# A change to a kernel

A Trainium2 kernel in raw Bass. Each change is traced through the code before it is run; then its result is given, and at the end why.

## The inputs

From the reference program:

~~~python
kernel_name = 'mk_decoder_preln_d1_seqx_r8_17dff2'
~~~

The reference program's inputs, by name, type and shape:

~~~text
x: float32 [8, 128, 512]
ctx_4096: float32 [8, 128, 512]
L0_attn_Wq: float32 [512, 4096]
L0_attn_Wk: float32 [512, 1024]
L0_attn_Wv: float32 [512, 1024]
L0_attn_Wo: float32 [4096, 512]
L0_xattn_Wq: float32 [128, 128]
L0_xattn_bq: float32 [128]
L0_xattn_Wk: float32 [128, 128]
L0_xattn_bk: float32 [128]
L0_xattn_Wv: float32 [128, 128]
L0_xattn_bv: float32 [128]
L0_xattn_proj_k: float32 [512, 32]
L0_xattn_proj_v: float32 [512, 32]
L0_xattn_Wm: float32 [128, 128]
L0_xattn_bm: float32 [128]
L0_ffn_A_w: float32 [512, 512]
L0_ffn_B_w: float32 [512, 512]
L0_ffn_Wq_w: float32 [16, 512]
L0_ffn_keys: float32 [64, 16]
~~~

## The kernel

This version passes the check below. Parts that the changes do not touch are left out, as marked.

~~~python
import concourse.bass as bass
import numpy as np
from concourse import mybir
from contextlib import ExitStack
F32 = mybir.dt.float32
F32R = mybir.dt.float32r
BF16 = mybir.dt.bfloat16
ALU = mybir.AluOpType
ACT = mybir.ActivationFunctionType
AX = mybir.AxisListType
P = 128
B = 8
HID = 512
C = HID // P
KVH = 8
GRP = 4
H = KVH * GRP
D = 128
WIN = 64
BLK = 32
NB = P // BLK
SPAN = WIN + BLK
LW = [BLK * (i + 1) for i in range(NB)]
LO = [sum(LW[:i]) for i in range(NB)]
LT = sum(LW)
HALF = B // 2
N = KVH * B
NQ = N // HALF
VR = 3
THETA = 10000.0
GATE_NORM = 16.0
EPS = 1e-5
BIG = 1e30
XH, XK = 16, 32
XD = P // XH
XJ = XH * XK // P
NT = HID // P
E_NUM, RANK, TOP_K, RDIM = 64, 8, 16, 16
SCALING = 2.0
K_ID, K_COS, K_SIN, K_MS, K_ML = 0, P, 2 * P, 3 * P, 3 * P + NB * SPAN
K_AB = K_ML + HID
K_ALL = K_AB + P + LT
# ... lines 43 to 69 left out
XG = XH // XJ
R_HM, R_GM = 0, XH
R_WQ = R_GM + XG
R_WK, R_WV, R_WM, R_B = R_WQ + P, R_WQ + 2 * P, R_WQ + 3 * P, R_WQ + 4 * P
R_ALL = R_B + 4
BY_HEAD = np.arange(P).reshape(XD, XH).T.reshape(P)
def head_masks():
    head = np.arange(P)[:, None] // XD
    return np.concatenate([head == np.arange(XH)[None, :], head % XG == np.arange(XG)[None, :]], 1).astype(np.float32)
# ... lines 79 to 93 left out
UNITS = weight_units()
SLOTS = 4
NUMBER = {u[:3]: i for i, u in enumerate(UNITS)}
LOADS = [2 if u[0] == "kv" else 1 for u in UNITS]
def landed(u):
    return 16 * sum(LOADS[v] for v in range(u % SLOTS, u + 1, SLOTS))
def units_at(n):
    return [i for i, u in enumerate(UNITS) if u[3] == n]
BASE = 16512
KB = 1024
def build(nc, x, consts, small, ctxT, proj, keysT, Wr, Wq, Wk, Wv, Wo, AT, BT, out):
    with ExitStack() as ctx:
        program(nc, ctx, x, consts, small, ctxT, proj, keysT, Wr, Wq, Wk, Wv, Wo, AT, BT, out)
def program(nc, ctx, x, consts, small, ctxT, proj, keysT, Wr, Wq, Wk, Wv, Wo, AT, BT, out):
    sem = lambda n: ctx.enter_context(nc.semaphore(n))
    at = lambda n, s, o, d=F32: nc.alloc_sbuf_tensor_at(n, s, d, offset=BASE + o)
    taken = [0]
    def sb(name, shape, dtype=F32):
        size = int(np.prod(shape[1:])) * (2 if dtype == BF16 else 4)
        place = taken[0]
        taken[0] += -(-size // 32) * 32
        assert BASE + taken[0] <= 229344, (name, taken[0])
        return at(name, shape, place, dtype)
# ... lines 117 to 131 left out
    xs = sb("xs", [P, B, HID])
# ... lines 133 to 175 left out
    mv2 = sb("mv2", [P, B, 2])
# ... lines 177 to 180 left out
    rs2 = sb("rs2", [P, B])
# ... lines 182 to 191 left out
    xrz = sb("xrz", [P, 2, XH])
# ... lines 193 to 201 left out
    gt = sb("gt", [P, E_NUM])
    hms = sb("hms", [P, XH])
    kvb = sb("kvb", [P, 2, XK])
    WQ, WOH = 32 * KB, 64 * KB
    FIN = 148 * KB
# ... lines 207 to 213 left out
    h2 = at("h2", [P, 2, HID], 0)
    qx = at("qx", [P, 2, HID], 4 * KB)
    ex = at("ex", [P, 3, XH, XK], 8 * KB)
    xo = at("xo", [P, HID], 14 * KB)
    pxT = at("pxT", [P, 2, XJ, HID], 16 * KB)
    kbd = at("kbd", [P, 2, XH, XK], WOH)
    vbd = at("vbd", [P, XG, XK], WOH + 4 * KB)
    h3 = at("h3", [P, HID], WOH + 6 * KB)
    vbT = at("vbT", [P, 2, P], WOH + 8 * KB)
    h3T = at("h3T", [P, C, P], WOH + 12 * KB)
    zg = at("zg", [P, HID], WOH + 14 * KB)
    h3T_hi, h3T_lo, zgT_hi, zgT_lo = (at(n, [P, C, P], 96 * KB + 2 * KB * i, F32R)
                                      for i, n in enumerate(("h3T_hi", "h3T_lo", "zgT_hi", "zgT_lo")))
    fin = at("fin", [P, 2, HID], FIN)
    ident = cst[:, K_ID:K_ID + P]
    mask_w = cst[:, K_MS:K_MS + NB * SPAN]
    mask_l = cst[:, K_ML:K_ML + HID]
    wqT, wkT, wvT, wmT = (cs[:, o:o + P] for o in (R_WQ, R_WK, R_WV, R_WM))
    bq, bk, bv, bm = (cs[:, R_B + i:R_B + i + 1] for i in range(4))
    hmask = cs[:, R_HM:R_HM + XH]
    gmask = cs[:, R_GM:R_GM + XG]
    bank = [ctx.enter_context(nc.psum_tensor(f"bank{i}", [P, HID], F32)) for i in range(8)]
    Qp, TQ, TE, Sp, Lp, PO, Wp, Kp = bank
    h_banks = [Sp, Lp, TQ, TE]
    b_query, b_mix, b_route, b_z = Qp, PO, Kp, Wp
# ... lines 239 to 328 left out
    vbT_ps = sem("vbT_ps")
    vbT_ok = sem("vbT_ok")
    moments2 = sem("moments2")
    ve2_ok = sem("ve2_ok")
    ln2_ok = sem("ln2_ok")
    y2_ok = sem("y2_ok")
    newton2 = sem("newton2")
    rs2_ok = sem("rs2_ok")
    h2_ok = sem("h2_ok")
    qx_ps = sem("qx_ps")
    qx_ok = sem("qx_ok")
    xs_ps = sem("xs_ps")
    xmax_ok = sem("xmax_ok")
    xsub_ok = sem("xsub_ok")
    xexp_ok = sem("xexp_ok")
    xsum_ok = sem("xsum_ok")
    xrz_ok = sem("xrz_ok")
    xn_ok = sem("xn_ok")
    xt_ps = sem("xt_ps")
# ... lines 348 to 360 left out
    h3T_lo_ok = sem("h3T_lo_ok")
    router_ok = sem("router_ok")
    rs_ps = sem("rs_ps")
    sc_ok = sem("sc_ok")
    marks = sem("marks")
    nt_ok = sem("nt_ok")
    es_ok = sem("es_ok")
    gate_steps = sem("gate_steps")
    z_ps = sem("z_ps")
    zg_ok = sem("zg_ok")
    zT_ps = sem("zT_ps")
    zT_ok = sem("zT_ok")
    zT_lo_ok = sem("zT_lo_ok")
    f_ps = sem("f_ps")
    fin_ok = sem("fin_ok")
    stored = [sem("stored0"), sem("stored1")]
    def spread(ap, n):
        return ap.unsqueeze(2).broadcast_to([ap.shape[0], ap.shape[1], n])
    def table(lo, n):
        return cst[:, lo:lo + D].unsqueeze(1).broadcast_to([P, n, D])
    def banded(to=SPAN):
        return pw[:, 0:NB * (P + BLK)].rearrange("p (i s) -> p i s", i=NB)[:, :, 0:to]
    def steps(n, lag):
        return 0 <= n - lag < N
    def quad(n, ahead):
        m = (n + ahead) // HALF
        return m if 0 <= m < NQ else None
    block = ctx.enter_context(nc.Block())
    @block.sync
    def _(sp):
# ... lines 391 to 406 left out
        for b in range(B):
            sp.dma_start(xs[:, b, :], x[b]).then_inc(x_in[b], 16)
            if b == 1:
                sp.dma_start(ident, consts[:, K_ID:K_ID + P]).then_inc(ident_in, 16)
# ... lines 411 to 433 left out
    def _(pe):
        def of_token(b):
            return [[t[:, c, b * P:(b + 1) * P] for c in range(C)] for t in (hT_hi, hT_lo)]
        def transpose_h(b):
            pe.wait_ge(h_ok, b + 1)
            if b >= HALF:
                pe.wait_ge(hT_lo_ok, b - HALF + 1)
            for c in range(C):
                mm = pe.transpose(h_banks[b % 4][:, c * P:(c + 1) * P], h[:, b % HALF, c * P:(c + 1) * P], ident)
            mm.then_inc(hT_ps, 1)
# ... lines 444 to 459 left out
        def transpose_kr(m):
            pe.wait_ge(krope_ok, m + 1)
            pe.wait_ge(v_ok, min(2 * (m + 1) + 2, 2 * NQ))
            for y in range(HALF):
                mm = pe.transpose(Kp[:, y * P:(y + 1) * P], kr[:, y, :], ident)
            mm.then_inc(krT_ps, 1)
        def transpose_ks(m):
            pe.wait_ge(knorm_ok, m + 1)
            pe.wait_ge(krT_ok, m + 1)
            for y in range(HALF):
                mm = pe.transpose(Kp[:, y * P:(y + 1) * P], ek[:, y, :], ident)
            mm.then_inc(ksT_ps, 1)
        def decays(m, y):
            if y == 0:
                pe.wait_ge(glo_ok, m + 1)
                pe.wait_ge(ksT_ok, m + 1)
            else:
                pe.wait_ge(dec_ok, HALF * m + y)
            if m == 0 and y == 0:
                pe.wait_ge(ab_ok, 1)
            pe.matmul(Kp[:, 0:P + LT], g_hi[:, y, :], ab[:, :], start=True, stop=False)
            pe.matmul(Kp[:, 0:P + LT], g_lo[:, y, :], ab[:, :], start=False, stop=True).then_inc(dec_ps, 1)
# ... lines 482 to 494 left out
        def transpose_q(n):
            pe.wait_ge(qrope_ok, n + 1)
            if n:
                pe.wait_ge(qrT_ok, n)
            for g in range(GRP):
                mm = pe.transpose(TQ[:, g * P:(g + 1) * P], qr[:, g, :], ident)
            mm.then_inc(qrT_ps, 1)
        def transpose_qe(n):
            pe.wait_ge(qnorm_ok, n + 1)
            if n:
                pe.wait_ge(qdT_ok, n)
            for g in range(GRP):
                mm = pe.transpose(TE[:, g * P:(g + 1) * P], eq[:, g, :], ident)
            mm.then_inc(qeT_ps, 1)
        def scores(n):
            b = n % B
            if n % HALF == 0:
                pe.wait_ge(krT_ok, n // HALF + 1)
            pe.wait_ge(qrT_ok, n + 1)
            if n:
                pe.wait_ge(ssub_ok, n)
            for i in range(NB):
                mm = pe.matmul(Sp[:, i * SPAN:(i + 1) * SPAN], qrT[:, i, :, :].rearrange("p h t -> p (h t)"),
                               krT[:, b, BLK * i:BLK * i + SPAN], start=True, stop=True)
            mm.then_inc(s_ps, 1)
# ... lines 520 to 530 left out
        def transpose_p(n):
            pe.wait_ge(p_ok, n + 1)
            if n:
                pe.wait_ge(ob_ok, n)
            for i in range(NB):
                mm = pe.transpose(PO[:, i * P:(i + 1) * P], pw[:, WIN + i * P:WIN + (i + 1) * P], ident)
            mm.then_inc(pT_ps, 1)
        def mix(n):
            pe.wait_ge(pT_ok, n + 1)
            pe.wait_ge(v_ok, n // 2 + 1)
            pe.matmul(PO[:, :], v[:, n % (VR * HALF), :], pT[:, :], start=True, stop=True).then_inc(o_ps, 1)
# ... lines 542 to 563 left out
        def keys_values():
            pe.wait_ge(small_in, 16)
            pe.wait_ge(cp_ok, 1)
            pe.matmul(Wp[:, 0:B * XK], wkT, cp[:, 0, :, :].rearrange("p b k -> p (b k)"), start=True, stop=True)
            pe.matmul(Wp[:, B * XK:2 * B * XK], wvT, cp[:, 1, :, :].rearrange("p b k -> p (b k)"),
                      start=True, stop=True).then_inc(kvx_ps, 1)
        def router_matrix():
            pe.wait_ge(router_in, 32)
            pe.wait_ge(kvb_ok, 2)
            for c in range(C):
                mm = pe.matmul(PO[:, c * E_NUM:(c + 1) * E_NUM], wr[:, c * P:(c + 1) * P], keys[:, :],
                               start=True, stop=True)
            mm.then_inc(router_ps, 1)
# ... lines 577 to 629 left out
            if w in (1, 2) and m_kv is not None:
                project_kv(m_kv, w - 1, 1)
            if w == 0 and m_dec is not None:
                decays(m_dec, 3)
            if steps(n, 1):
                linear_scores(n - 1)
            if w == 3 and m_turn is not None:
                decays(m_turn, 0)
        def query(b):
            pe.wait_ge(h2_ok, b + 1)
            if b >= 2:
                pe.wait_ge(vbT_ok, b - 1)
            elif b == 1:
                pe.wait_ge(qx_ok, 1)
            else:
                pe.wait_ge(q_ok, N)
            pe.matmul(b_query[:, :], wqT, h2[:, b % 2, :], start=True, stop=True).then_inc(qx_ps, 1)
        def xscores(b, i):
            t = NT * b + i
            pe.wait_ge(qx_ok, b + 1)
            pe.wait_ge(kbd_ok, b + 1)
            if t == 0:
                pe.wait_ge(qrT_ok, N)
            if t == 1:
                pe.wait_ge(qdT_ok, N)
            if t >= 2:
                pe.wait_ge(xsub_ok, t - 1)
            pe.matmul(b_scores[t % 2][:, :], qx[:, b % 2, i * P:(i + 1) * P],
                      kbd[:, b % 2, :, :].rearrange("p h k -> p (h k)"), start=True, stop=True).then_inc(xs_ps, 1)
        def xtranspose(t):
            pe.wait_ge(xn_ok, t + 1)
            if t == 0:
                pe.wait_ge(ssub_ok, N)
            if t == 1:
                pe.wait_ge(lin_ok, N)
            if t >= 2:
                pe.wait_ge(xt_ok, t - 1)
            for j in range(XJ):
                mm = pe.transpose(b_turned[t % 2][:, j * P:(j + 1) * P],
                                  ex[:, t % 3, :, :].rearrange("p h k -> p (h k)")[:, j * P:(j + 1) * P], ident)
            mm.then_inc(xt_ps, 1)
        def vtranspose(b):
            pe.wait_ge(vbd_ok, b + 1)
            pe.wait_ge(qx_ok, min(b + 2, B))
            pe.transpose(b_query[:, 0:P], vbd[:, :, :].rearrange("p h k -> p (h k)"), ident).then_inc(vbT_ps, 1)
# ... lines 675 to 685 left out
        def xout(b):
            pe.wait_ge(xo_ok, b + 1)
            pe.matmul(b_mix[:, :], wmT, xo[:, :], start=True, stop=True).then_inc(wm_ps, 1)
        def tokens(b):
            pe.wait_ge(h3_ok, b + 1)
            if b:
                pe.wait_ge(sc_ok, b)
            else:
                pe.wait_ge(dec_ok, N)
            for c in range(C):
                mm = pe.transpose(b_route[:, c * P:(c + 1) * P], h3[:, c * P:(c + 1) * P], ident)
            mm.then_inc(h3T_ps, 1)
        def router_scores(b):
            pe.wait_ge(h3T_ok, b + 1)
            for c in range(C):
                mm = pe.matmul(b_route[:, 0:E_NUM], h3T[:, c, :], router[:, c, :], start=(c == 0), stop=(c == C - 1))
            mm.then_inc(rs_ps, 1)
        def product(hi, lo, a):
            for c in range(C):
                pe.matmul(b_z[:, :], hi[:, c, :], wq_hi[a][:, c, :], start=(c == 0), stop=False)
                pe.matmul(b_z[:, :], hi[:, c, :], wq_lo[a][:, c, :], start=False, stop=False)
                mm = pe.matmul(b_z[:, :], lo[:, c, :], wq_hi[a][:, c, :], start=False, stop=(c == C - 1))
            return mm
        def down(b):
            if b:
                pe.wait_ge(fin_ok, b)
            else:
                pe.wait_ge(w_ok, NUMBER["q", KVH, C - 1] + 1)
                pe.wait_ge(x1_ok, N)
            pe.wait_ge(h3T_lo_ok, b + 1)
            product(h3T_hi, h3T_lo, 0).then_inc(z_ps, 1)
        def turn(b):
            pe.wait_ge(zg_ok, b + 1)
            for c in range(C):
                mm = pe.transpose(b_z[:, c * P:(c + 1) * P], zg[:, c * P:(c + 1) * P], ident)
            mm.then_inc(zT_ps, 1)
        def up(b):
            if b == 0:
                pe.wait_ge(bt_ok, C)
            pe.wait_ge(zT_lo_ok, b + 1)
            product(zgT_hi, zgT_lo, 1).then_inc(f_ps, 1)
        query(0)
        for s in range(B + 3):
            fa, fb = s - 2, s - 3
            attends, mixes, routes, leaves = s < B, 1 <= s <= B, 0 <= fa < B, 0 <= fb
            if attends:
                xscores(s, 0)
            if mixes:
                xtranspose(NT * s - 2)
            if s + 1 < B:
                query(s + 1)
            if leaves:
                turn(fb)
            if attends:
                xscores(s, 1)
            if mixes:
                xtranspose(NT * s - 1)
            if attends:
                vtranspose(s)
            if leaves:
                up(fb)
            if routes:
                tokens(fa)
            if attends:
                xscores(s, 2)
            if mixes:
                xmix(s - 1)
# ... lines 753 to 764 left out
    def _(act):
        act.preload_act_table_set("natural_log_exp_and_others")
        def rsqrt(g):
            of = slice(g * HALF, (g + 1) * HALF)
            act.wait_ge(var_ok, g + 1)
            act.activation(lnv[:, of], veps[:, of], ACT.Ln).then_inc(lnv_ok, 1)
            act.wait_ge(lnv_ok, g + 1)
            act.activation(rstd[:, of], lnv[:, of], ACT.Exp, scale=-0.5).then_inc(std_ok, 1)
        def hi_h(b):
            act.wait_ge(hT_ps, b + 1)
            act.activation(hT_hi[:, :, b * P:(b + 1) * P], h_banks[b % 4][:, :].rearrange("p (c t) -> p c t", c=C),
                           ACT.Copy).then_inc(hT_ok, 1)
        def hi(u):
            kind, k, c, _ = UNITS[u]
            act.wait_ge(raw_in[u % SLOTS], landed(u))
            source = raw[:, u % SLOTS, :]
            if kind == "kv":
                if k >= 1:
                    act.wait_ge(kv_ps, 4 * k)
                act.activation(wkv_hi[:, 2 * c:2 * c + 2, :], source.rearrange("p (c d) -> p c d", c=2), ACT.Copy).then_inc(hi_ok, 1)
            elif kind == "o":
                if k >= 2:
# ... lines 787 to 810 left out
        def gate_abs(m):
            act.wait_ge(kall_ok, 2 * m + 2)
            if m:
                act.wait_ge(glo_ok, m)
            act.activation(gate[:, :, :], kall[:, :, :], ACT.Abs).then_inc(gabs_ok, 1)
        def gate_exp(m):
            act.wait_ge(gabs_ok, m + 1)
            act.activation(gate[:, :, :], gate[:, :, :], ACT.Exp, scale=-1.0).then_inc(gexp_ok, 1)
        def gate_ln(m):
            act.wait_ge(gexp_ok, m + 1)
            act.activation(gate[:, :, :], gate[:, :, :], ACT.Ln, bias=1.0).then_inc(gln_ok, 1)
        def exp_k(m):
            act.wait_ge(ksub_ok, m + 1)
            act.activation(ek[:, :, :], ek[:, :, :], ACT.Exp).then_inc(kexp_ok, 1)
        def gate_hi(m):
            act.wait_ge(gate_ok, m + 1)
            if m:
                act.wait_ge(dec_ps, HALF * m)
            act.activation(g_hi[:, :, :], gate[:, :, :], ACT.Copy).then_inc(ghi_ok, 1)
        def copy_krT(m):
            act.wait_ge(krT_ps, m + 1)
            if m >= 2:
                act.wait_ge(s_ps, HALF * (m - 1))
            to = HALF * (m % 2)
            act.activation(krT[:, to:to + HALF, WIN:WIN + P], Kp[:, :].rearrange("p (y s) -> p y s", y=HALF),
                           ACT.Copy).then_inc(krT_ok, 1)
        def copy_ksT(m):
            act.wait_ge(ksT_ps, m + 1)
            if m:
                act.wait_ge(kd_ok, m)
            act.activation(ksT[:, :, :], Kp[:, :].rearrange("p (y s) -> p y s", y=HALF), ACT.Copy).then_inc(ksT_ok, 1)
        def exp_dec(m, y):
            act.wait_ge(dec_ps, HALF * m + y + 1)
            if m >= 2:
                act.wait_ge(l_ps, HALF * (m - 1))
            act.activation(dec[:, HALF * (m % 2) + y, :], Kp[:, 0:P + LT], ACT.Exp).then_inc(dec_ok, 1)
        def copy_q(n):
            act.wait_ge(q_ps, n + 1)
            if n:
                act.wait_ge(qrope_b, n)
                act.wait_ge(qmax_ok, n)
            act.activation(qs[:, :, :], Qp[:, :].rearrange("p (g d) -> p g d", g=GRP), ACT.Copy).then_inc(q_ok, 1)
        def exp_q(n):
            act.wait_ge(qmax_ok, n + 1)
            if n:
                act.wait_ge(qeT_ps, n)
                act.wait_ge(qrz_ok, n)
            for g in range(GRP):
                op = act.activation(eq[:, g, :], qs[:, g, :], ACT.Exp, bias=qmx[:, g:g + 1], accum_out=qsm[:, g:g + 1])
            op.then_inc(qexp_ok, 1)
        def copy_qrT(n):
            act.wait_ge(qrT_ps, n + 1)
            if n:
                act.wait_ge(s_ps, n)
            act.activation(qrT[:, :, :, :], TQ[:, :].rearrange("p (h i t) -> p i h t", h=GRP, i=NB),
                           ACT.Copy).then_inc(qrT_ok, 1)
        def exp_s(n):
            act.wait_ge(ssub_ok, n + 1)
            act.activation(banded(), banded(), ACT.Exp).then_inc(sexp_ok, 1)
        def copy_o(n):
            act.wait_ge(o_ps, n + 1)
            if n:
                act.wait_ge(of_ok, n)
            act.activation(ob[:, :, :].rearrange("p h (i t) -> p i h t", i=NB),
                           PO[:, :].rearrange("p (i h t) -> p i h t", i=NB, h=GRP), ACT.Copy).then_inc(ob_ok, 1)
        def widen(n):
            act.wait_ge(ob_ok, n + 1)
            if n:
                act.wait_ge(w_ps, n)
            act.activation(oF[:, :, :], ob[:, :, :], ACT.Copy).then_inc(of_ok, 1)
        def rsqrt2(g):
            of = slice(g * HALF, (g + 1) * HALF)
            act.wait_ge(ve2_ok, g + 1)
            act.activation(ln2[:, of], ve2[:, of], ACT.Ln).then_inc(ln2_ok, 1)
            act.wait_ge(ln2_ok, g + 1)
            act.activation(y2[:, of], ln2[:, of], ACT.Exp, scale=-0.5).then_inc(y2_ok, 1)
# ... lines 887 to 972 left out
        def rsqrt3(b):
            act.wait_ge(ve3_ok, b + 1)
            act.activation(ln3[:, :], ve3[:, :], ACT.Ln).then_inc(ln3_ok, 1)
            act.wait_ge(ln3_ok, b + 1)
            act.activation(y3[:, :], ln3[:, :], ACT.Exp, scale=-0.5).then_inc(y3_ok, 1)
        def copy_query(b):
            act.wait_ge(qx_ps, b + 1)
            if b >= 2:
                act.wait_ge(xs_ps, NT * (b - 1))
            act.activation(qx[:, b % 2, :], b_query[:, :], ACT.Identity, bias=bq).then_inc(qx_ok, 1)
        def xexp(t):
            act.wait_ge(xsub_ok, t + 1)
            act.activation(ex[:, t % 3, :, :], ex[:, t % 3, :, :], ACT.Exp).then_inc(xexp_ok, 1)
        def copy_xt(b, i):
            t = NT * b + i
            act.wait_ge(xt_ps, t + 1)
            if b >= 2:
                act.wait_ge(xv_ps, b - 1)
            act.activation(pxT[:, b % 2, :, i * P:(i + 1) * P], b_turned[t % 2][:, :].rearrange("p (j n) -> p j n", j=XJ),
                           ACT.Copy).then_inc(xt_ok, 1)
        def copy_vT(b):
            act.wait_ge(vbT_ps, b + 1)
            if b >= 2:
                act.wait_ge(xv_ps, b - 1)
            act.activation(vbT[:, b % 2, :], b_query[:, 0:P], ACT.Copy).then_inc(vbT_ok, 1)
        def copy_mix(b):
            act.wait_ge(xv_ps, b + 1)
            if b:
                act.wait_ge(wm_ps, b)
            act.activation(xo[:, :], b_mix[:, :], ACT.Copy).then_inc(xo_ok, 1)
        def copy_h3T(b):
            act.wait_ge(h3T_ps, b + 1)
            if b:
                act.wait_ge(z_ps, b)
                act.wait_ge(h3T_lo_ok, b)
            turned = b_route[:, :].rearrange("p (c t) -> p c t", c=C)
            act.activation(h3T_hi[:, :, :], turned, ACT.Copy)
            act.activation(h3T[:, :, :], turned, ACT.Copy).then_inc(h3T_ok, 1)
        def copy_router_scores(b):
            act.wait_ge(rs_ps, b + 1)
            if b:
                act.wait_ge(marks, 5 * b - 3)
            act.activation(sc[:, :], b_route[:, 0:E_NUM], ACT.Copy).then_inc(sc_ok, 1)
        def exp_router(b):
            act.wait_ge(nt_ok, b + 1)
            if b:
                act.wait_ge(gate_steps, 4 * b - 3)
            act.activation(esc[:, :], sc[:, :], ACT.Exp, bias=ntop[:, 0:1]).then_inc(es_ok, 1)
        def copy_zT(b):
            act.wait_ge(zT_ps, b + 1)
            if b:
                act.wait_ge(f_ps, b)
            act.activation(zgT_hi[:, :, :], b_z[:, :].rearrange("p (c t) -> p c t", c=C), ACT.Copy).then_inc(zT_ok, 1)
        copy_query(0)
        for s in range(B + 3):
            fa, fb = s - 2, s - 3
            attends, mixes, routes, leaves = s < B, 1 <= s <= B, 0 <= fa < B, 0 <= fb
            if s + 1 < B:
                copy_query(s + 1)
            if leaves:
                copy_zT(fb)
            if routes:
                rsqrt3(fa)
            if mixes:
                copy_xt(s - 1, 2)
            if attends:
                xexp(NT * s)
            if mixes:
                copy_xt(s - 1, 3)
            if attends:
                copy_vT(s)
                xexp(NT * s + 1)
            if routes:
                copy_h3T(fa)
            if attends:
                xexp(NT * s + 2)
            if mixes:
                copy_mix(s - 1)
            if routes:
                copy_router_scores(fa)
            if attends:
                copy_xt(s, 0)
            if routes:
                exp_router(fa)
            if attends:
                xexp(NT * s + 3)
            if attends:
                copy_xt(s, 1)
            if s == 0:
                for u in units_at(N):
                    hi(u)
    @block.vector
    def _(dve):
        def variances(g):
            for b in range(g * HALF, (g + 1) * HALF):
                dve.wait_ge(x_in[b], 16)
                dve.bn_stats(stats[:, b, :], xs[:, b, :]).then_inc(stats_ok, 1)
                dve.wait_ge(stats_ok, b + 1)
                dve.bn_aggr(mv[:, b, :], stats[:, b, :]).then_inc(mv_ok, 1)
            of = slice(g * HALF, (g + 1) * HALF)
            dve.wait_ge(mv_ok, HALF * g + HALF)
            dve.tensor_scalar(veps[:, of], mv[:, of, 1], EPS, None, ALU.add).then_inc(var_ok, 1)
        def normalise(g):
            of = slice(g * HALF, (g + 1) * HALF)
# ... lines 1077 to 1080 left out
            dve.wait_ge(newton_ok, 4 * g + 2)
            dve.tensor_scalar(newt[:, of], newt[:, of], -0.5, 1.5, ALU.mult, ALU.add).then_inc(newton_ok, 1)
            dve.wait_ge(newton_ok, 4 * g + 3)
            dve.tensor_tensor(rstd[:, of], rstd[:, of], newt[:, of], ALU.mult).then_inc(newton_ok, 1)
# ... lines 1085 to 1090 left out
        def lo_h(b):
            cols = slice(b * P, (b + 1) * P)
            dve.wait_ge(hT_ok, b + 1)
            dve.tensor_tensor(hT_lo[:, :, cols], h_banks[b % 4][:, :].rearrange("p (c t) -> p c t", c=C),
                              hT_hi[:, :, cols].bitcast(F32), ALU.subtract).then_inc(hT_lo_ok, 1)
        def lo(u):
            kind, k, c, _ = UNITS[u]
# ... lines 1098 to 1107 left out
        def softmax_k(m):
            dve.wait_ge(kall_ok, 2 * m + 2)
            dve.tensor_reduce(kmx[:, :], kall[:, :, :], AX.X, ALU.max).then_inc(kmax_ok, 1)
            dve.wait_ge(kmax_ok, m + 1)
            if m:
                dve.wait_ge(ksT_ps, m)
            dve.tensor_tensor(ek[:, :, :], kall[:, :, :], spread(kmx[:, :], D), ALU.subtract).then_inc(ksub_ok, 1)
        def sum_k(m):
            dve.wait_ge(kexp_ok, m + 1)
            dve.tensor_reduce(ksm[:, :], ek[:, :, :], AX.X, ALU.add).then_inc(ksum_ok, 1)
            dve.wait_ge(ksum_ok, m + 1)
            if m:
                dve.wait_ge(knorm_ok, m)
            dve.reciprocal(krz[:, :], ksm[:, :]).then_inc(krz_ok, 1)
        def gate_k(m):
            dve.wait_ge(gln_ok, m + 1)
            dve.scalar_tensor_tensor(out=gate[:, :, :], in0=kall[:, :, :], scalar=0.0, in1=gate[:, :, :], op0=ALU.min,
                                     op1=ALU.subtract).then_inc(gate_ok, 1)
        def decay_k(m):
            dve.wait_ge(dec_ok, HALF * m + HALF)
            dve.wait_ge(ksT_ok, m + 1)
            of = HALF * (m % 2)
            for i in range(NB):
                to = dec[:, of:of + HALF, P + LO[i]:P + LO[i] + LW[i]]
                op = dve.tensor_tensor(to, ksT[:, :, 0:LW[i]], to, ALU.mult)
            op.then_inc(kd_ok, 1)
        def max_q(n):
            dve.wait_ge(q_ok, n + 1)
            if n:
                dve.wait_ge(qexp_ok, n)
            dve.tensor_reduce(qmx[:, :], qs[:, :, :], AX.X, ALU.max, negate=True).then_inc(qmax_ok, 1)
        def recip_q(n):
            dve.wait_ge(qexp_ok, n + 1)
            if n:
                dve.wait_ge(qnorm_ok, n)
            dve.reciprocal(qrz[:, :], qsm[:, :]).then_inc(qrz_ok, 1)
        def decay_q(n):
            b = n % B
            dve.wait_ge(qeT_ps, n + 1)
            dve.wait_ge(dec_ok, n + 1)
            if n:
                dve.wait_ge(l_ps, n)
            dve.tensor_tensor(qdT[:, :, :].rearrange("p i (h t) -> p i h t", h=GRP),
                              TE[:, :].rearrange("p (h i t) -> p i h t", h=GRP, i=NB),
                              dec[:, b, 0:P].rearrange("p (i t) -> p i t", i=NB).unsqueeze(2)
                              .broadcast_to([P, NB, GRP, BLK]), ALU.mult).then_inc(qdT_ok, 1)
        def softmax_s(n):
            dve.wait_ge(s_ps, n + 1)
            dve.tensor_tensor(Sp[:, 0:NB * SPAN], Sp[:, 0:NB * SPAN], mask_w, ALU.add).then_inc(smask_ok, 1)
            dve.wait_ge(smask_ok, n + 1)
            keyed = Sp[:, 0:NB * SPAN].rearrange("p (i s) -> p i s", i=NB)
            dve.tensor_reduce(smx[:, :], keyed, AX.X, ALU.max).then_inc(smax_ok, 1)
            dve.wait_ge(smax_ok, n + 1)
            if n:
                dve.wait_ge(pT_ps, n)
            dve.tensor_tensor(banded(), keyed, spread(smx[:, :], SPAN), ALU.subtract).then_inc(ssub_ok, 1)
        def sum_s(n):
            dve.wait_ge(sexp_ok, n + 1)
            dve.tensor_reduce(ssm[:, :], banded(), AX.X, ALU.add).then_inc(ssum_ok, 1)
            dve.wait_ge(ssum_ok, n + 1)
            if n:
                dve.wait_ge(p_ok, n)
            dve.reciprocal(srz[:, :], ssm[:, :]).then_inc(srz_ok, 1)
        def causal(n):
            dve.wait_ge(l_ps, n + 1)
            if n:
                dve.wait_ge(pT_ok, n)
            dve.scalar_tensor_tensor(out=lT[:, :], in0=Lp[:, :], scalar=BIG, in1=mask_l, op0=ALU.min,
                                     op1=ALU.mult).then_inc(lin_ok, 1)
        def join(n):
            dve.wait_ge(pT_ps, n + 1)
            dve.wait_ge(lin_ok, n + 1)
            if n:
                dve.wait_ge(o_ps, n)
            dve.tensor_tensor(pT[:, :], PO[:, :], lT[:, :], ALU.add).then_inc(pT_ok, 1)
        def residual(n):
            b = n % B
            dve.wait_ge(w_ps, n + 1)
            if n >= B:
                dve.wait_ge(x1_ok, n - B + 1)
            dve.tensor_tensor(xs[:, b, :], Wp[:, :], xs[:, b, :], ALU.add).then_inc(x1_ok, 1)
        def moments(b):
            dve.wait_ge(x1_ok, N - B + b + 1)
            dve.bn_stats(st2[:, b, :], xs[:, b, :]).then_inc(moments2, 1)
            dve.wait_ge(moments2, 2 * b + 1)
            dve.bn_aggr(mv2[:, b, :], st2[:, b, :]).then_inc(moments2, 1)
        def variance(g):
            of = slice(g * HALF, (g + 1) * HALF)
            dve.wait_ge(moments2, 2 * (HALF * g + HALF))
            dve.tensor_scalar(ve2[:, of], mv2[:, of, 1], EPS, None, ALU.add).then_inc(ve2_ok, 1)
        def newton(g):
            of = slice(g * HALF, (g + 1) * HALF)
            dve.wait_ge(y2_ok, g + 1)
            dve.tensor_tensor(nt2[:, of], y2[:, of], y2[:, of], ALU.mult).then_inc(newton2, 1)
            dve.wait_ge(newton2, 3 * g + 1)
            dve.tensor_tensor(nt2[:, of], nt2[:, of], ve2[:, of], ALU.mult).then_inc(newton2, 1)
            dve.wait_ge(newton2, 3 * g + 2)
            dve.tensor_scalar(nt2[:, of], nt2[:, of], -0.5, 1.5, ALU.mult, ALU.add).then_inc(newton2, 1)
            dve.wait_ge(newton2, 3 * g + 3)
            dve.tensor_tensor(rs2[:, of], y2[:, of], nt2[:, of], ALU.mult).then_inc(rs2_ok, 1)
        def normalise2(b):
            dve.wait_ge(rs2_ok, b // HALF + 1)
            if b == 0:
                dve.wait_ge(q_ps, N)
            if b >= 2:
                dve.wait_ge(qx_ps, b - 1)
            dve.tensor_scalar(h2[:, b % 2, :], xs[:, b, :], mv2[:, b, 0:1], rs2[:, b:b + 1], ALU.subtract,
                              ALU.mult).then_inc(h2_ok, 1)
        def context_bias():
            dve.wait_ge(small_in, 16)
            dve.tensor_scalar(hms[:, :], hmask, float(XD) ** -0.5, None, ALU.mult).then_inc(hms_ok, 1)
            dve.wait_ge(bias_ps, 1)
            dve.tensor_scalar(kvb[:, 0, :], PO[:, 0:XK], bk, None, ALU.mult).then_inc(kvb_ok, 1)
            dve.tensor_scalar(kvb[:, 1, :], PO[:, XK:2 * XK], bv, None, ALU.mult).then_inc(kvb_ok, 1)
        def context_keys():
            dve.wait_ge(kvb_ok, 2)
            dve.wait_ge(kvx_ps, 1)
            for a in range(2):
                dve.tensor_tensor(kvx[:, a, :, :], Wp[:, a * B * XK:(a + 1) * B * XK].rearrange("p (b k) -> p b k", b=B),
                                  kvb[:, a, :].unsqueeze(1).broadcast_to([P, B, XK]), ALU.add).then_inc(kvx_ok, 1)
        dve.memset(krT[:, :, 0:WIN], 0.0).then_inc(pads_ok, 1)
        dve.memset(pw[:, :], 0.0).then_inc(pads_ok, 1)
# ... lines 1230 to 1298 left out
        def xmax(t):
            dve.wait_ge(xs_ps, t + 1)
            dve.tensor_reduce(xmx[:, t % 2, :], b_scores[t % 2][:, :].rearrange("p (h k) -> p h k", h=XH), AX.X,
                              ALU.max).then_inc(xmax_ok, 1)
            dve.wait_ge(xmax_ok, t + 1)
            if t >= 3:
                dve.wait_ge(xt_ps, t - 2)
            dve.tensor_tensor(ex[:, t % 3, :, :], b_scores[t % 2][:, :].rearrange("p (h k) -> p h k", h=XH),
                              spread(xmx[:, t % 2, :], XK), ALU.subtract).then_inc(xsub_ok, 1)
        def xsum(t):
            dve.wait_ge(xexp_ok, t + 1)
            dve.tensor_reduce(xsm[:, t % 2, :], ex[:, t % 3, :, :], AX.X, ALU.add).then_inc(xsum_ok, 1)
            dve.wait_ge(xsum_ok, t + 1)
            if t >= 2:
                dve.wait_ge(xn_ok, t - 1)
            dve.reciprocal(xrz[:, t % 2, :], xsm[:, t % 2, :]).then_inc(xrz_ok, 1)
        def second_residual(b):
            dve.wait_ge(wm_ps, b + 1)
            dve.scalar_tensor_tensor(out=xs[:, b, :], in0=b_mix[:, :], scalar=bm, in1=xs[:, b, :], op0=ALU.add,
                                     op1=ALU.add).then_inc(x2_ok, 1)
        def stats3(b):
            dve.wait_ge(x2_ok, b + 1)
            dve.bn_stats(st3[:, :], xs[:, b, :]).then_inc(moments3, 1)
            dve.wait_ge(moments3, 2 * b + 1)
            dve.bn_aggr(mv3[:, :], st3[:, :]).then_inc(moments3, 1)
            dve.wait_ge(moments3, 2 * b + 2)
            dve.tensor_scalar(ve3[:, :], mv3[:, 1:2], EPS, None, ALU.add).then_inc(ve3_ok, 1)
        def normalise3(b):
            dve.wait_ge(y3_ok, b + 1)
            dve.scalar_tensor_tensor(out=nta3[:, :], in0=y3[:, :], scalar=ve3[:, 0:1], in1=y3[:, :], op0=ALU.mult,
                                     op1=ALU.mult).then_inc(newton3, 1)
            dve.wait_ge(newton3, 3 * b + 1)
            dve.tensor_scalar(ntb3[:, :], nta3[:, :], -0.5, 1.5, ALU.mult, ALU.add).then_inc(newton3, 1)
            dve.wait_ge(newton3, 3 * b + 2)
            dve.tensor_tensor(rs3[:, :], y3[:, :], ntb3[:, :], ALU.mult).then_inc(newton3, 1)
            dve.wait_ge(newton3, 3 * b + 3)
            if b:
                dve.wait_ge(h3T_ps, b)
            dve.tensor_scalar(h3[:, :], xs[:, b, :], mv3[:, 0:1], rs3[:, 0:1], ALU.subtract, ALU.mult).then_inc(h3_ok, 1)
        def choose_mark(b):
            dve.wait_ge(sc_ok, b + 1)
# ... lines 1340 to 1344 left out
            dve.max(top2[:, :], sc1[:, :]).then_inc(marks, 1)
            dve.wait_ge(marks, 5 * b + 3)
            dve.match_replace(out=sc2[:, :], in_to_replace=top2[:, :], in_values=sc1[:, :],
                              imm_value=-3e38).then_inc(marks, 1)
            dve.wait_ge(marks, 5 * b + 4)
            dve.tensor_scalar(sc2[:, :], sc2[:, :], -2e38, None, ALU.is_lt).then_inc(marks, 1)
        def choose_gate(b):
            dve.wait_ge(marks, 5 * b + 5)
            dve.wait_ge(es_ok, b + 1)
            dve.tensor_tensor(gt[:, :], esc[:, :], sc2[:, :], ALU.mult).then_inc(gate_steps, 1)
            dve.wait_ge(gate_steps, 4 * b + 1)
            dve.tensor_reduce(gsum[:, :], gt[:, :], AX.X, ALU.add).then_inc(gate_steps, 1)
            dve.wait_ge(gate_steps, 4 * b + 2)
            dve.reciprocal(grz[:, :], gsum[:, :]).then_inc(gate_steps, 1)
            dve.wait_ge(gate_steps, 4 * b + 3)
            dve.tensor_scalar(gt[:, :], gt[:, :], grz[:, 0:1], SCALING, ALU.mult, ALU.mult).then_inc(gate_steps, 1)
        def gated(b):
            dve.wait_ge(z_ps, b + 1)
            dve.wait_ge(gate_steps, 4 * b + 4)
            if b:
                dve.wait_ge(zT_ps, b)
            dve.tensor_tensor(zg[:, :].rearrange("p (e r) -> p e r", r=RANK),
                              b_z[:, :].rearrange("p (e r) -> p e r", r=RANK),
                              spread(gt[:, :], RANK), ALU.mult).then_inc(zg_ok, 1)
        def lo_zT(b):
            dve.wait_ge(zT_ok, b + 1)
            if b:
                dve.wait_ge(f_ps, b)
            dve.tensor_tensor(zgT_lo[:, :, :], b_z[:, :].rearrange("p (c t) -> p c t", c=C),
                              zgT_hi[:, :, :].bitcast(F32), ALU.subtract).then_inc(zT_lo_ok, 1)
        def finish(b):
            dve.wait_ge(f_ps, b + 1)
            if b >= 2:
                dve.wait_ge(stored[b % 2], 16 * (b // 2))
            dve.tensor_tensor(fin[:, b % 2, :], b_z[:, :], xs[:, b, :], ALU.add).then_inc(fin_ok, 1)
        for s in range(B + 3):
            fa, fb = s - 2, s - 3
            attends, mixes, routes, leaves = s < B, 1 <= s <= B, 0 <= fa < B, 0 <= fb
            if leaves:
                lo_zT(fb)
            if attends:
                xmax(NT * s)
            if routes:
                normalise3(fa)
            if attends:
                xmax(NT * s + 1)
                xsum(NT * s)
            if s == 0:
                newton(1)
            if attends and not leaves:
                xmax(NT * s + 2)
            if attends:
                xsum(NT * s + 1)
            if leaves:
                finish(fb)
            if attends and leaves:
                xmax(NT * s + 2)
            if attends and not leaves:
                xmax(NT * s + 3)
            if attends:
                xsum(NT * s + 2)
            if routes:
                choose_mark(fa)
            if attends and leaves:
                xmax(NT * s + 3)
            if routes:
                choose_gate(fa)
            if attends:
                xsum(NT * s + 3)
            if s + 2 < B:
                normalise2(s + 2)
            if routes:
                gated(fa)
            if mixes:
                second_residual(s - 1)
                stats3(s - 1)
    @block.gpsimd
    def _(pool):
        def swapped_sin(src, to, n):
            for a in range(2):
                half, other = slice(a * (D // 2), (a + 1) * (D // 2)), slice((1 - a) * (D // 2), (2 - a) * (D // 2))
                sin = cst[:, K_SIN + a * (D // 2):K_SIN + (a + 1) * (D // 2)].unsqueeze(1).broadcast_to([P, n, D // 2])
                op = pool.tensor_tensor(to[:, :, half], src[:, :, other], sin, ALU.mult)
            return op
        def rotate_q(n):
# ... lines 1430 to 1437 left out
            pool.wait_ge(qrope_b, n + 1)
            pool.tensor_tensor(qr[:, :, :], qr[:, :, :], qswap[:, :, :], ALU.add).then_inc(qrope_ok, 1)
        def normalise_q(n):
            pool.wait_ge(qrz_ok, n + 1)
            pool.tensor_tensor(eq[:, :, :], eq[:, :, :], spread(qrz[:, :], D), ALU.mult).then_inc(qnorm_ok, 1)
        def normalise_p(n):
            pool.wait_ge(srz_ok, n + 1)
            pool.tensor_tensor(banded(), banded(), spread(srz[:, :], SPAN), ALU.mult).then_inc(p_ok, 1)
        def rotate_k_cos(m):
            pool.wait_ge(kall_ok, 2 * m + 2)
            if m:
                pool.wait_ge(krT_ps, m)
            pool.tensor_tensor(kr[:, :, :], kall[:, :, :], table(K_COS, HALF), ALU.mult).then_inc(krope_a, 1)
        def rotate_k_sin(m):
            if m:
                pool.wait_ge(krope_ok, m)
            swapped_sin(kall, kswap, HALF).then_inc(krope_b, 1)
        def rotate_k_add(m):
            pool.wait_ge(krope_a, m + 1)
            pool.wait_ge(krope_b, m + 1)
            pool.tensor_tensor(kr[:, :, :], kr[:, :, :], kswap[:, :, :], ALU.add).then_inc(krope_ok, 1)
        def gate_lo(m):
            pool.wait_ge(ghi_ok, m + 1)
            if m:
                pool.wait_ge(dec_ps, HALF * m)
            pool.tensor_tensor(g_lo[:, :, :], gate[:, :, :], g_hi[:, :, :].bitcast(F32), ALU.subtract).then_inc(glo_ok, 1)
        def normalise_k(m):
            pool.wait_ge(krz_ok, m + 1)
            pool.tensor_tensor(ek[:, :, :], ek[:, :, :], spread(krz[:, :], D), ALU.mult).then_inc(knorm_ok, 1)
# ... lines 1467 to 1472 left out
        for n in range(-1, N + 3):
# ... lines 1474 to 1496 left out
            if w == 3:
                m = quad(n, 5)
                if m is not None and m >= 1:
                    rotate_k_sin(m)
        def own_keys(b):
            if b >= 2:
                pool.wait_ge(xs_ps, NT * (b - 1))
            pool.tensor_tensor(kbd[:, b % 2, :, :], kvx[:, 0, b, :].unsqueeze(1).broadcast_to([P, XH, XK]),
                               spread(hms[:, :], XK), ALU.mult).then_inc(kbd_ok, 1)
        def own_values(b):
            if b:
                pool.wait_ge(vbT_ps, b)
            pool.tensor_tensor(vbd[:, :, :], kvx[:, 1, b, :].unsqueeze(1).broadcast_to([P, XG, XK]),
                               spread(gmask, XK), ALU.mult).then_inc(vbd_ok, 1)
        def split_up(c):
            u = NUMBER["q", KVH + 1, c]
            pool.wait_ge(hi_ok, u + 1)
            pool.tensor_tensor(wq_lo[1][:, c, :], raw[:, u % SLOTS, :], wq_hi[1][:, c, :].bitcast(F32),
                               ALU.subtract).then_inc(bt_ok, 1)
        def lo_h3T(b):
            pool.wait_ge(h3T_ok, b + 1)
            if b:
                pool.wait_ge(z_ps, b)
            pool.tensor_tensor(h3T_lo[:, :, :], h3T[:, :, :], h3T_hi[:, :, :].bitcast(F32),
                               ALU.subtract).then_inc(h3T_lo_ok, 1)
        pool.wait_ge(w_ps, N - B)
        pool.wait_ge(hms_ok, 1)
        pool.wait_ge(kvx_ok, 2)
        own_keys(0)
        for s in range(B + 2):
            for i in range(NT):
                t = NT * s + i
                if i == 0 and s < B:
                    own_values(s)
                if s < B:
                    pool.wait_ge(xrz_ok, t + 1)
                    pool.tensor_tensor(ex[:, t % 3, :, :], ex[:, t % 3, :, :], spread(xrz[:, t % 2, :], XK),
                                       ALU.mult).then_inc(xn_ok, 1)
                if i == 0 and s + 1 < B:
                    own_keys(s + 1)
                if i == 1 and s >= 2:
                    lo_h3T(s - 2)
                if s == 1:
                    split_up(i)
def kernel(**inputs):
    import numpy as _np
    import concourse.bacc as _bacc
    from concourse import mybir as _mybir
    from concourse.bass_utils import run_bass_kernel_spmd as _run
    nc = _bacc.Bacc("TRN2", target_bir_lowering=False, num_devices=1)
    g = {n: _np.asarray(a) for n, a in inputs.items()}
    X = "L0_xattn_"
    column = lambda n: g[X + n].reshape(P, 1)
    by_head = lambda n: g[X + n].reshape(P, -1)[BY_HEAD]
    ins = {
        "x": g["x"],
        "consts": constants(),
        "small": _np.concatenate([head_masks(), by_head("Wq").T, by_head("Wk").T, by_head("Wv").T, g[X + "Wm"].T[BY_HEAD],
                                  by_head("bq"), by_head("bk"), by_head("bv"), column("bm")], axis=1),
        "ctxT": g["ctx_4096"].transpose(0, 2, 1),
        "proj": _np.concatenate([g[X + "proj_k"], g[X + "proj_v"]], axis=1),
        "keysT": g["L0_ffn_keys"].T,
        "Wr": g["L0_ffn_Wq_w"],
        "Wq": g["L0_attn_Wq"], "Wk": g["L0_attn_Wk"], "Wv": g["L0_attn_Wv"], "Wo": g["L0_attn_Wo"],
        "AT": g["L0_ffn_A_w"].T, "BT": g["L0_ffn_B_w"].T,
    }
    arrays, args = {}, []
    for name, a in ins.items():
        a = _np.ascontiguousarray(a)
        arrays[f"in_{name}"] = a
        args.append(nc.dram_tensor(f"in_{name}", a.shape, _mybir.dt.from_np(a.dtype), kind="ExternalInput").ap())
    args.append(nc.dram_tensor("out_x", (B, P, HID), _mybir.dt.float32, kind="ExternalOutput").ap())
    build(nc, *args)
    r = _run(nc, [arrays], core_ids=[0])
    return r.results[0]["out_x"]
~~~

## The check

Each version is built for the chip and then run in the instruction-level simulator with its race detector on. The run must end, and the outputs must be finite and agree with the reference within bounds. A version can fail by a data race, a semaphore race, a deadlock, NaN or inf, wrong values, a read of memory that it has not written, or a refusal by the build. The simulator fills memory that was never written with NaN and refuses most reads of bytes that still belong to an earlier tile.

## Change 1, to the kernel above

~~~diff
--- before.py
+++ after.py
@@ -222,6 +222,8 @@
     vbT = at("vbT", [P, 2, P], WOH + 8 * KB)
     h3T = at("h3T", [P, C, P], WOH + 12 * KB)
     zg = at("zg", [P, HID], WOH + 14 * KB)
+    zs = at("zs", [P, HID], WOH + 16 * KB)
+    fs = at("fs", [P, HID], WOH + 18 * KB)
     h3T_hi, h3T_lo, zgT_hi, zgT_lo = (at(n, [P, C, P], 96 * KB + 2 * KB * i, F32R)
                                       for i, n in enumerate(("h3T_hi", "h3T_lo", "zgT_hi", "zgT_lo")))
     fin = at("fin", [P, 2, HID], FIN)
@@ -335,6 +337,7 @@
     newton2 = sem("newton2")
     rs2_ok = sem("rs2_ok")
     h2_ok = sem("h2_ok")
+    h2_later = sem("h2_later")
     qx_ps = sem("qx_ps")
     qx_ok = sem("qx_ok")
     xs_ps = sem("xs_ps")
@@ -367,6 +370,8 @@
     es_ok = sem("es_ok")
     gate_steps = sem("gate_steps")
     z_ps = sem("z_ps")
+    zs_ok = sem("zs_ok")
+    fs_ok = sem("fs_ok")
     zg_ok = sem("zg_ok")
     zT_ps = sem("zT_ps")
     zT_ok = sem("zT_ok")
@@ -636,7 +641,10 @@
             if w == 3 and m_turn is not None:
                 decays(m_turn, 0)
         def query(b):
-            pe.wait_ge(h2_ok, b + 1)
+            if b < 2:
+                pe.wait_ge(h2_ok, b + 1)
+            else:
+                pe.wait_ge(h2_later, b - 1)
             if b >= 2:
                 pe.wait_ge(vbT_ok, b - 1)
             elif b == 1:
@@ -708,7 +716,7 @@
             return mm
         def down(b):
             if b:
-                pe.wait_ge(fin_ok, b)
+                pe.wait_ge(fs_ok, b)
             else:
                 pe.wait_ge(w_ok, NUMBER["q", KVH, C - 1] + 1)
                 pe.wait_ge(x1_ok, N)
@@ -734,12 +742,12 @@
                 xtranspose(NT * s - 2)
             if s + 1 < B:
                 query(s + 1)
-            if leaves:
-                turn(fb)
             if attends:
                 xscores(s, 1)
             if mixes:
                 xtranspose(NT * s - 1)
+            if leaves:
+                turn(fb)
             if attends:
                 vtranspose(s)
             if leaves:
@@ -1023,14 +1031,22 @@
             if b:
                 act.wait_ge(f_ps, b)
             act.activation(zgT_hi[:, :, :], b_z[:, :].rearrange("p (c t) -> p c t", c=C), ACT.Copy).then_inc(zT_ok, 1)
+        def copy_z(b):
+            act.wait_ge(z_ps, b + 1)
+            if b:
+                act.wait_ge(zg_ok, b)
+            act.activation(zs[:, :], b_z[:, :], ACT.Copy).then_inc(zs_ok, 1)
+        def copy_f(b):
+            act.wait_ge(f_ps, b + 1)
+            if b:
+                act.wait_ge(fin_ok, b)
+            act.activation(fs[:, :], b_z[:, :], ACT.Copy).then_inc(fs_ok, 1)
         copy_query(0)
         for s in range(B + 3):
             fa, fb = s - 2, s - 3
             attends, mixes, routes, leaves = s < B, 1 <= s <= B, 0 <= fa < B, 0 <= fb
             if s + 1 < B:
                 copy_query(s + 1)
-            if leaves:
-                copy_zT(fb)
             if routes:
                 rsqrt3(fa)
             if mixes:
@@ -1039,9 +1055,13 @@
                 xexp(NT * s)
             if mixes:
                 copy_xt(s - 1, 3)
+            if leaves:
+                copy_zT(fb)
             if attends:
                 copy_vT(s)
                 xexp(NT * s + 1)
+            if leaves:
+                copy_f(fb)
             if routes:
                 copy_h3T(fa)
             if attends:
@@ -1056,6 +1076,8 @@
                 exp_router(fa)
             if attends:
                 xexp(NT * s + 3)
+            if routes:
+                copy_z(fa)
             if attends:
                 copy_xt(s, 1)
             if s == 0:
@@ -1209,8 +1231,6 @@
             dve.wait_ge(rs2_ok, b // HALF + 1)
             if b == 0:
                 dve.wait_ge(q_ps, N)
-            if b >= 2:
-                dve.wait_ge(qx_ps, b - 1)
             dve.tensor_scalar(h2[:, b % 2, :], xs[:, b, :], mv2[:, b, 0:1], rs2[:, b:b + 1], ALU.subtract,
                               ALU.mult).then_inc(h2_ok, 1)
         def context_bias():
@@ -1351,6 +1371,8 @@
         def choose_gate(b):
             dve.wait_ge(marks, 5 * b + 5)
             dve.wait_ge(es_ok, b + 1)
+            if b:
+                dve.wait_ge(zg_ok, b)
             dve.tensor_tensor(gt[:, :], esc[:, :], sc2[:, :], ALU.mult).then_inc(gate_steps, 1)
             dve.wait_ge(gate_steps, 4 * b + 1)
             dve.tensor_reduce(gsum[:, :], gt[:, :], AX.X, ALU.add).then_inc(gate_steps, 1)
@@ -1358,36 +1380,24 @@
             dve.reciprocal(grz[:, :], gsum[:, :]).then_inc(gate_steps, 1)
             dve.wait_ge(gate_steps, 4 * b + 3)
             dve.tensor_scalar(gt[:, :], gt[:, :], grz[:, 0:1], SCALING, ALU.mult, ALU.mult).then_inc(gate_steps, 1)
-        def gated(b):
-            dve.wait_ge(z_ps, b + 1)
-            dve.wait_ge(gate_steps, 4 * b + 4)
-            if b:
-                dve.wait_ge(zT_ps, b)
-            dve.tensor_tensor(zg[:, :].rearrange("p (e r) -> p e r", r=RANK),
-                              b_z[:, :].rearrange("p (e r) -> p e r", r=RANK),
-                              spread(gt[:, :], RANK), ALU.mult).then_inc(zg_ok, 1)
         def lo_zT(b):
             dve.wait_ge(zT_ok, b + 1)
             if b:
                 dve.wait_ge(f_ps, b)
             dve.tensor_tensor(zgT_lo[:, :, :], b_z[:, :].rearrange("p (c t) -> p c t", c=C),
                               zgT_hi[:, :, :].bitcast(F32), ALU.subtract).then_inc(zT_lo_ok, 1)
-        def finish(b):
-            dve.wait_ge(f_ps, b + 1)
-            if b >= 2:
-                dve.wait_ge(stored[b % 2], 16 * (b // 2))
-            dve.tensor_tensor(fin[:, b % 2, :], b_z[:, :], xs[:, b, :], ALU.add).then_inc(fin_ok, 1)
         for s in range(B + 3):
             fa, fb = s - 2, s - 3
             attends, mixes, routes, leaves = s < B, 1 <= s <= B, 0 <= fa < B, 0 <= fb
-            if leaves:
-                lo_zT(fb)
             if attends:
                 xmax(NT * s)
             if routes:
                 normalise3(fa)
             if attends:
                 xmax(NT * s + 1)
+            if leaves:
+                lo_zT(fb)
+            if attends:
                 xsum(NT * s)
             if s == 0:
                 newton(1)
@@ -1395,8 +1405,6 @@
                 xmax(NT * s + 2)
             if attends:
                 xsum(NT * s + 1)
-            if leaves:
-                finish(fb)
             if attends and leaves:
                 xmax(NT * s + 2)
             if attends and not leaves:
@@ -1411,10 +1419,6 @@
                 choose_gate(fa)
             if attends:
                 xsum(NT * s + 3)
-            if s + 2 < B:
-                normalise2(s + 2)
-            if routes:
-                gated(fa)
             if mixes:
                 second_residual(s - 1)
                 stats3(s - 1)
@@ -1522,22 +1526,58 @@
         pool.wait_ge(w_ps, N - B)
         pool.wait_ge(hms_ok, 1)
         pool.wait_ge(kvx_ok, 2)
+        def normalise2(b):
+            pool.wait_ge(rs2_ok, b // HALF + 1)
+            pool.wait_ge(qx_ps, b - 1)
+            pool.tensor_scalar(h2[:, b % 2, :], xs[:, b, :], mv2[:, b, 0:1], rs2[:, b:b + 1], ALU.subtract,
+                               ALU.mult).then_inc(h2_later, 1)
+        def xnorm(t):
+            pool.wait_ge(xrz_ok, t + 1)
+            pool.tensor_tensor(ex[:, t % 3, :, :], ex[:, t % 3, :, :], spread(xrz[:, t % 2, :], XK),
+                               ALU.mult).then_inc(xn_ok, 1)
+        def gated(b):
+            pool.wait_ge(zs_ok, b + 1)
+            pool.wait_ge(gate_steps, 4 * b + 4)
+            if b:
+                pool.wait_ge(zT_ps, b)
+            pool.tensor_tensor(zg[:, :].rearrange("p (e r) -> p e r", r=RANK),
+                               zs[:, :].rearrange("p (e r) -> p e r", r=RANK),
+                               spread(gt[:, :], RANK), ALU.mult).then_inc(zg_ok, 1)
+        def finish(b):
+            pool.wait_ge(fs_ok, b + 1)
+            if b >= 2:
+                pool.wait_ge(stored[b % 2], 16 * (b // 2))
+            pool.tensor_tensor(fin[:, b % 2, :], fs[:, :], xs[:, b, :], ALU.add).then_inc(fin_ok, 1)
         own_keys(0)
-        for s in range(B + 2):
-            for i in range(NT):
-                t = NT * s + i
-                if i == 0 and s < B:
-                    own_values(s)
-                if s < B:
-                    pool.wait_ge(xrz_ok, t + 1)
-                    pool.tensor_tensor(ex[:, t % 3, :, :], ex[:, t % 3, :, :], spread(xrz[:, t % 2, :], XK),
-                                       ALU.mult).then_inc(xn_ok, 1)
-                if i == 0 and s + 1 < B:
-                    own_keys(s + 1)
-                if i == 1 and s >= 2:
-                    lo_h3T(s - 2)
-                if s == 1:
-                    split_up(i)
+        for s in range(B + 3):
+            fa, fb = s - 2, s - 3
+            attends, routes, leaves = s < B, 0 <= fa < B, 0 <= fb
+            if attends:
+                own_values(s)
+            if s + 2 < B:
+                normalise2(s + 2)
+            if s + 1 < B:
+                own_keys(s + 1)
+            if attends:
+                xnorm(NT * s)
+            if leaves:
+                finish(fb)
+            if routes:
+                lo_h3T(fa)
+            if s == 1:
+                split_up(0)
+                split_up(1)
+            if attends:
+                xnorm(NT * s + 1)
+                xnorm(NT * s + 2)
+            if s == 1:
+                split_up(2)
+            if attends:
+                xnorm(NT * s + 3)
+            if routes:
+                gated(fa)
+            if s == 1:
+                split_up(3)
 def kernel(**inputs):
     import numpy as _np
     import concourse.bacc as _bacc
~~~

### Trace

1. The hunks, in order.
- Buffers: `zs` at WOH + 16 KB (80 to 82 KB) and `fs` at WOH + 18 KB (82 to 84 KB), `[P, HID]` fp32.
- Semaphores: `h2_later`, `zs_ok`, `fs_ok`.
- PE: `query` waits `h2_later` for b >= 2. `down` waits `fs_ok` instead of `fin_ok`. `turn` moves after `xtranspose(NT*s - 1)`.
- ACT: new `copy_z` and `copy_f` read bank Wp (`b_z`). `copy_zT` moves later.
- DVE: `normalise2` loses its `qx_ps` wait. `choose_gate` gains `zg_ok`. `gated` and `finish` go, and `lo_zT` moves.
- Pool: gains `normalise2`, `gated`, `finish`; the loop becomes `range(B + 3)`, with `own_keys(s+1)` before `xnorm(NT*s)`.

2. Place of `zs` and `fs`. From WOH, `kbd` takes 64 to 68 KB, `vbd` begins at 68, `h3` at 70, `vbT` at 72, `h3T` at 76 and `zg` at 78, ending at 80. The `h3T_hi` family begins at 96. Nothing printed lies in 80 to 84. The declarations at lines 207 to 213 are left out, so the older tenant is unseen. The first write is `copy_z(0)` behind `z_ps >= 1`, whose matmuls follow `x1_ok >= N` on PE. Thus an attention weight living there has had its last reader.

3. Does every `h2` slot still get written before its read, and no sooner than its slot frees? The DVE loop used to make b = 2..7. Pool now makes the same, s = 0..5. `normalise2(2)` increments `h2_later` to 1 and `query(2)` waits `b - 1` = 1; `query(7)` waits 6, the sixth increment. b = 0 and 1 stay with `h2_ok`; their calls are in left-out lines, and `query(0)`, `query(1)` wait 1 and 2 as before. Slot reuse: `pool.wait_ge(qx_ps, b - 1)` means that `query(b-2)` has read the slot. At b = 2 that is 1; at b = 7 it is 6.

4. Inputs of Pool's `normalise2`: `rs2_ok` 1 for b = 2, 3 and 2 for 4..7. `newton(g)` waits for `y2`, which follows `ve2`, which waited for `moments2` of the whole group; those waited for `x1_ok`. So `xs`, `mv2`, `rs2` are all visible. The later overwrite of `xs[:, b]` by `second_residual(b)` waits `wm_ps >= b + 1`, which descends from `query(b)` and hence from `h2_later`. Two fp32 `[P, 1]` scalars share a dtype, and every operand is in SBUF.

5. Could Pool touch PSUM now? `gated` reads `zs`, `gt`; `finish` reads `fs`, `xs`. None is a bank. The Trainium skill's PSUM page says GpSimd cannot access PSUM, and the ACT copies serve exactly that restriction. All three Pool operations work within a partition, so each Q7 core reads its own partitions.

6. Bank Wp, one block b:
- `down(b)` gives `z_ps`; `copy_z` waits `z_ps >= b+1` and gives `zs_ok`; `gated` waits it and gives `zg_ok`; `turn(b)` writes Wp only after `zg_ok >= b+1`.
- `copy_zT` waits `zT_ps`; `lo_zT` waits `zT_ok`, so the two reads of Wp do not overlap; `up(b)` waits `zT_lo_ok`.
- `copy_f` waits `f_ps >= b+1`; `down(b+1)` waits `fs_ok >= b+1`.
At b = 1 `down` needs `fs_ok` 1, given by `copy_f(0)`. `fin_ok` is no longer needed there, because `finish` does not read the bank. No two engines meet in the bank.

7. Reuse of the staging buffers. `copy_z(b)` waits `zg_ok >= b`, the finish of `gated(b-1)` reading `zs`. `copy_f(b)` waits `fin_ok >= b`, the finish of `finish(b-1)` reading `fs`. `gated(b)` waits `zT_ps >= b` before writing `zg`. `finish(b)` keeps `stored[b % 2] >= 16*(b//2)`: b = 2 needs 16, b = 7 needs 48 on `stored[1]`.

8. `gt` used to be read and rewritten on DVE alone, behind DVE's own waits. `gated(b-1)` on Pool reads it and `choose_gate(b)` rewrites it. `dve.wait_ge(zg_ok, b)` covers that for b >= 1. It also carries `gate_steps >= 4b`, since Pool's `gated(b-1)` waited `4*(b-1)+4`; the removed DVE wait on that count is therefore replaced. The forward edge is `gate_steps >= 4b+4` on Pool.

9. Other removed DVE waits: `z_ps`, `zT_ps`, `f_ps`, `stored`, `qx_ps`. Did another DVE write lean on them? `lo_zT` has its own `f_ps >= b` for `zgT_lo`. `h3` has `h3T_ps`, `ex` has `xt_ps`, `xrz` has `xn_ok`, `xs` has `wm_ps`. `finish(b)` on Pool reads `xs[:, b]` after `x2_ok`, through `stats3`, `h3_ok`, `h3T`, `z`, `zg`, `f`, `fs_ok`. Each is carried by its own wait.

10. Deadlock, step s = 4 (fa = 2, fb = 1).
- Pool: `own_values(4)` needs `vbT_ps` 4, `normalise2(6)` needs `qx_ps` 5 (`query(4)`, PE step 3), `own_keys(5)` needs `xs_ps` 16 (`xscores(3, 3)`, whose call is left out but belongs to step 3). None waits on `xnorm(16)`.
- PE: `xscores(4,0)`, `xtranspose(14)`, `query(5)` (needs `h2_later` 4, from Pool step 3), `xscores(4,1)`, `xtranspose(15)` (`xn_ok` 16, Pool step 3), `turn(1)` (`zg_ok` 2, Pool step 3).
- ACT: `copy_query(5)`, `rsqrt3(2)`, `copy_xt(3,2)`, `xexp(16)`, `copy_xt(3,3)`, `copy_zT(1)` all have producers: `stats3(2)` of DVE step 3 for `rsqrt3(2)`, `xmax(16)` below for `xexp(16)`, the others above.
- DVE: `xmax(16)`, `normalise3(2)`, `xmax(17)`, then `lo_zT(1)`, after which `xsum(16)` runs.
- PE `vtranspose(4)`, `up(1)`; ACT `copy_vT(4)`, `xexp(17)`, `copy_f(1)`. Pool: `xnorm(16)`, `finish(1)`.

11. Does `xnorm(17)` standing behind `finish(1)` and `lo_h3T(2)` close a loop? `lo_h3T(2)` needs `copy_h3T(2)`, after `copy_f(1)`, and `tokens(2)`, after `up(1)`; neither needs `xnorm(17)`. DVE `xsum(18)` needs `xn_ok` 17, that is `xnorm(16)`, which precedes `finish`. `xsum(19)` needs `xnorm(17)`. `xmax(18)` needs `xt_ps` 16, and `xmax(19)` needs `xt_ps` 17 from `xnorm(16)`. No loop.

12. `copy_z(2)` sits before `copy_xt(4,1)` on ACT. It waits for `down(2)`, whose position is left out. What could stand before it on PE and need `copy_xt(4,1)`? The first to need `xt_ok` 18 is `xtranspose(19)`, and it is issued in step 5. `down(2)` itself needs `fs_ok` 2 and `h3T_lo_ok` 3, both earlier. `gated(2)` then needs `zT_ps` 2, from `turn(1)`. It drains.

13. First trips: at s = 0 `normalise2(2)` waits `qx_ps` 1 from `query(0)`, which needs `h2_ok`, not Pool. At s = 1 `split_up(0)` and `split_up(1)` need `hi` issued at the end of ACT step 0. At s = 2 `gated(0)` skips `zT_ps`. Last trips: s = 8 has `finish(5)`, `gated(6)`; s = 9 `finish(6)`, `lo_h3T(7)`, `gated(7)`; s = 10 `turn(7)`, `lo_zT(7)`, `up(7)`, `copy_f(7)`, `finish(7)`. Eight outputs are made.

14. Weighing: no fault was found. The arithmetic is unchanged, and the fp32 copies add no rounding. The riskiest new access is Pool's read of `gt` against DVE's rewrite, closed by `dve.wait_ge(zg_ok, b)`; next is the reuse of Wp by `down`, closed by `pe.wait_ge(fs_ok, b)`. What remains is the unseen declarations near 80 KB and the unseen tail of the PE step. The version is expected to pass.

Verdict before the run: it passes the check (chance of passing: 89 in 100).

### Result

The version passed the check. It also gave the right result on a Trainium2 chip.

## Why change 1 passed

A near version failed with a semaphore race:

~~~text
SemaphoreRace: PE (I-5401) waits for semaphore $207 h2_ok >= 2, which can be met by Pool (I-13253) (incremented it to 2) and also by DVE (I-11550) (incremented it to 3): on hardware the wait may pass after either.
~~~

From that version to this one:

~~~diff
--- before.py
+++ after.py
@@ -338,4 +338,5 @@
     rs2_ok = sem("rs2_ok")
     h2_ok = sem("h2_ok")
+    h2_later = sem("h2_later")
     qx_ps = sem("qx_ps")
     qx_ok = sem("qx_ok")
@@ -641,5 +642,8 @@
                 decays(m_turn, 0)
         def query(b):
-            pe.wait_ge(h2_ok, b + 1)
+            if b < 2:
+                pe.wait_ge(h2_ok, b + 1)
+            else:
+                pe.wait_ge(h2_later, b - 1)
             if b >= 2:
                 pe.wait_ge(vbT_ok, b - 1)
@@ -1368,4 +1372,6 @@
             dve.wait_ge(marks, 5 * b + 5)
             dve.wait_ge(es_ok, b + 1)
+            if b:
+                dve.wait_ge(zg_ok, b)
             dve.tensor_tensor(gt[:, :], esc[:, :], sc2[:, :], ALU.mult).then_inc(gate_steps, 1)
             dve.wait_ge(gate_steps, 4 * b + 1)
@@ -1525,5 +1531,5 @@
             pool.wait_ge(qx_ps, b - 1)
             pool.tensor_scalar(h2[:, b % 2, :], xs[:, b, :], mv2[:, b, 0:1], rs2[:, b:b + 1], ALU.subtract,
-                               ALU.mult).then_inc(h2_ok, 1)
+                               ALU.mult).then_inc(h2_later, 1)
         def xnorm(t):
             pool.wait_ge(xrz_ok, t + 1)
~~~

The place most easily broken is the split of the `h2` writers. DVE still makes slots 0 and 1 (its calls are left out; the message shows a DVE increment of `h2_ok`), while Pool makes b = 2..7.

In the near version both incremented `h2_ok`, and `query(1)` waited for 2. Pool's `normalise2(2)` waits only for `rs2_ok` 1 and `pool.wait_ge(qx_ps, b - 1)`, that is 1 from `query(0)`, which of the `h2_ok` increments needs only the first. Nothing orders DVE's second increment before Pool's first. The message shows this order: Pool brings `h2_ok` to 2, DVE to 3. The wait could then pass with `h2[:, 1, :]` not yet written. The rule behind the message: an increment that a counting wait did not count, but that can meet it in place of one that it counted, must be ordered after the wait or after the increments that it counted, and Pool's first is ordered after neither. The harm on a chip is likely, not run.

Here Pool does `.then_inc(h2_later, 1)` and `query(b)` waits `pe.wait_ge(h2_later, b - 1)` for b >= 2: 1 for b = 2, 6 for b = 7. Each semaphore has one engine behind it, so each count names one write.

The added `dve.wait_ge(zg_ok, b)` answers no message shown. On the printed lines `lo_zT(b-1)`, earlier in the same DVE step, already waits `zT_ok`, which follows `zT_ps` and `zg_ok >= b`.

The trace in hindsight. The forecast was right. Step 3 decided it: it kept b = 0 and 1 on `h2_ok`, counted `h2_later` 1 and 6, and checked slot reuse through `qx_ps`. It did not ask what one shared semaphore would allow, which is the near version's fault. Step 14 ranked the `gt` rewrite as riskiest; its named line does order it, but so does the chain through `lo_zT(b-1)`, so that line is not the sole guard. Steps 2, 3, 10, 12 and 13 leaned on left-out lines: the older tenant of 80 to 84 KB, the `xscores(3, 3)` call, the position of `down` and the DVE calls for b = 0 and 1. The pass settles these for the simulator, and the chip run gave the right result too.

To carry over. When part of a loop's writes moves to another engine, check whether both engines increment one semaphore and whether any waited count can be reached by the new engine before the old one's increment. If so, give the moved writes their own semaphore and recount each wait.
